# Top MLP rewritten as split float32r products, with operand halves kept in freed CIN tiles

A Trainium2 kernel in raw Bass, reviewed for correctness before it was run.

## The reference

~~~python
import numpy as np
import jax
import jax.numpy as jnp
def _softmax(x, axis=-1):
    return jax.nn.softmax(x, axis=axis)
def _gelu(x):
    return jax.nn.gelu(x, approximate=True)
def _silu(x):
    return jax.nn.silu(x)
def _sigmoid(x):
    return jax.nn.sigmoid(x)
def _layernorm(x, axis=-1, eps=1e-05):
    m = jnp.mean(x, axis=axis, keepdims=True)
    v = jnp.var(x, axis=axis, keepdims=True)
    return (x - m) / jnp.sqrt(v + eps)
def _scatter_add(tgt, idx, src, axis=0):
    return tgt.at[idx].add(src)
def _segment_sum(src, seg, n):
    return jax.ops.segment_sum(src, seg, n)
kernel_name = 'mk_dlrm_tower_d1_rec_r8_466c62'
def setup_inputs(seed: int=0):
    np.random.seed(seed)
    _w = jnp.asarray
    def _rec_inputs():
        import jax
        import jax.numpy as jnp
        _tk = jax.random.key(seed)
        dense_ctx = jax.random.normal(jax.random.fold_in(_tk, 190), (512, 16), jnp.float32)
        ids = jnp.stack([jax.random.randint(jax.random.fold_in(_tk, 200 + f), (512,), 0, v, jnp.int32) for f, v in enumerate([125000, 125000, 125000, 1000, 12500, 12500, 1250, 12500, 1250, 1000, 1000, 1000, 12500, 1250, 1250, 1250, 1000, 12500, 12500, 12500, 1250, 1250, 1250, 1250, 1000, 1250, 1250, 1000, 1000, 1250, 1250, 1250])], axis=1)
        tbl_0 = 0.05 * jax.random.normal(jax.random.fold_in(_tk, 500 + 0), (125000, 64), jnp.float32)
        tbl_1 = 0.05 * jax.random.normal(jax.random.fold_in(_tk, 500 + 1), (125000, 64), jnp.float32)
        tbl_2 = 0.05 * jax.random.normal(jax.random.fold_in(_tk, 500 + 2), (125000, 64), jnp.float32)
        tbl_3 = 0.05 * jax.random.normal(jax.random.fold_in(_tk, 500 + 3), (1000, 64), jnp.float32)
        tbl_4 = 0.05 * jax.random.normal(jax.random.fold_in(_tk, 500 + 4), (12500, 64), jnp.float32)
        tbl_5 = 0.05 * jax.random.normal(jax.random.fold_in(_tk, 500 + 5), (12500, 64), jnp.float32)
        tbl_6 = 0.05 * jax.random.normal(jax.random.fold_in(_tk, 500 + 6), (1250, 64), jnp.float32)
        tbl_7 = 0.05 * jax.random.normal(jax.random.fold_in(_tk, 500 + 7), (12500, 64), jnp.float32)
        tbl_8 = 0.05 * jax.random.normal(jax.random.fold_in(_tk, 500 + 8), (1250, 64), jnp.float32)
        tbl_9 = 0.05 * jax.random.normal(jax.random.fold_in(_tk, 500 + 9), (1000, 64), jnp.float32)
        tbl_10 = 0.05 * jax.random.normal(jax.random.fold_in(_tk, 500 + 10), (1000, 64), jnp.float32)
        tbl_11 = 0.05 * jax.random.normal(jax.random.fold_in(_tk, 500 + 11), (1000, 64), jnp.float32)
        tbl_12 = 0.05 * jax.random.normal(jax.random.fold_in(_tk, 500 + 12), (12500, 64), jnp.float32)
        tbl_13 = 0.05 * jax.random.normal(jax.random.fold_in(_tk, 500 + 13), (1250, 64), jnp.float32)
        tbl_14 = 0.05 * jax.random.normal(jax.random.fold_in(_tk, 500 + 14), (1250, 64), jnp.float32)
        tbl_15 = 0.05 * jax.random.normal(jax.random.fold_in(_tk, 500 + 15), (1250, 64), jnp.float32)
        tbl_16 = 0.05 * jax.random.normal(jax.random.fold_in(_tk, 500 + 16), (1000, 64), jnp.float32)
        tbl_17 = 0.05 * jax.random.normal(jax.random.fold_in(_tk, 500 + 17), (12500, 64), jnp.float32)
        tbl_18 = 0.05 * jax.random.normal(jax.random.fold_in(_tk, 500 + 18), (12500, 64), jnp.float32)
        tbl_19 = 0.05 * jax.random.normal(jax.random.fold_in(_tk, 500 + 19), (12500, 64), jnp.float32)
        tbl_20 = 0.05 * jax.random.normal(jax.random.fold_in(_tk, 500 + 20), (1250, 64), jnp.float32)
        tbl_21 = 0.05 * jax.random.normal(jax.random.fold_in(_tk, 500 + 21), (1250, 64), jnp.float32)
        tbl_22 = 0.05 * jax.random.normal(jax.random.fold_in(_tk, 500 + 22), (1250, 64), jnp.float32)
        tbl_23 = 0.05 * jax.random.normal(jax.random.fold_in(_tk, 500 + 23), (1250, 64), jnp.float32)
        tbl_24 = 0.05 * jax.random.normal(jax.random.fold_in(_tk, 500 + 24), (1000, 64), jnp.float32)
        tbl_25 = 0.05 * jax.random.normal(jax.random.fold_in(_tk, 500 + 25), (1250, 64), jnp.float32)
        tbl_26 = 0.05 * jax.random.normal(jax.random.fold_in(_tk, 500 + 26), (1250, 64), jnp.float32)
        tbl_27 = 0.05 * jax.random.normal(jax.random.fold_in(_tk, 500 + 27), (1000, 64), jnp.float32)
        tbl_28 = 0.05 * jax.random.normal(jax.random.fold_in(_tk, 500 + 28), (1000, 64), jnp.float32)
        tbl_29 = 0.05 * jax.random.normal(jax.random.fold_in(_tk, 500 + 29), (1250, 64), jnp.float32)
        tbl_30 = 0.05 * jax.random.normal(jax.random.fold_in(_tk, 500 + 30), (1250, 64), jnp.float32)
        tbl_31 = 0.05 * jax.random.normal(jax.random.fold_in(_tk, 500 + 31), (1250, 64), jnp.float32)
        _rk = jax.random.fold_in(_tk, 7)
        W_top1 = 0.0693375 * jax.random.normal(jax.random.fold_in(_tk, 801), (208, 512), jnp.float32)
        W_top2 = 0.0441942 * jax.random.normal(jax.random.fold_in(_tk, 802), (512, 256), jnp.float32)
        W_top3 = 0.0625 * jax.random.normal(jax.random.fold_in(_tk, 803), (256, 1), jnp.float32)
        b_top1 = jnp.zeros((512,), jnp.float32)
        b_top2 = jnp.zeros((256,), jnp.float32)
        return (dense_ctx, ids, tbl_0, tbl_1, tbl_2, tbl_3, tbl_4, tbl_5, tbl_6, tbl_7, tbl_8, tbl_9, tbl_10, tbl_11, tbl_12, tbl_13, tbl_14, tbl_15, tbl_16, tbl_17, tbl_18, tbl_19, tbl_20, tbl_21, tbl_22, tbl_23, tbl_24, tbl_25, tbl_26, tbl_27, tbl_28, tbl_29, tbl_30, tbl_31, W_top1, b_top1, W_top2, b_top2, W_top3)
    dense_ctx, ids, tbl_0, tbl_1, tbl_2, tbl_3, tbl_4, tbl_5, tbl_6, tbl_7, tbl_8, tbl_9, tbl_10, tbl_11, tbl_12, tbl_13, tbl_14, tbl_15, tbl_16, tbl_17, tbl_18, tbl_19, tbl_20, tbl_21, tbl_22, tbl_23, tbl_24, tbl_25, tbl_26, tbl_27, tbl_28, tbl_29, tbl_30, tbl_31, W_top1, b_top1, W_top2, b_top2, W_top3 = _rec_inputs()
    def _L0_rec_setup():
        import jax, jax.numpy as jnp
        import numpy as np
        FIELD = 32
        DIM = 64
        LAYER_SIZE = (128, 128)
        def _cin(x, weights, biases):
            B, F, D = x.shape
            hidden = x
            finals = []
            n_layers = len(weights)
            for i, (w, b) in enumerate(zip(weights, biases)):
                size = w.shape[0]
                z = jnp.einsum('bhd,bfd->bhfd', hidden, x).reshape(B, hidden.shape[1] * F, D)
                y = jnp.einsum('bcd,oc->bod', z, w) + b[None, :, None]
                y = jax.nn.relu(y)
                if i != n_layers - 1:
                    hidden, direct = (y[:, :size // 2, :], y[:, size // 2:, :])
                else:
                    direct = y
                finals.append(direct)
            return jnp.concatenate(finals, axis=1).sum(-1)
        key = jax.random.key(seed)
        ks = jax.random.split(key, 5)
        B = 512
        x = jax.random.normal(ks[0], (B, FIELD, DIM), dtype=jnp.float32)
        field_nums = [FIELD]
        params = {}
        for i, size in enumerate(LAYER_SIZE):
            in_ch = field_nums[-1] * field_nums[0]
            fan = 1.0 / np.sqrt(in_ch)
            params[f'w{i}'] = jax.random.uniform(ks[1 + 2 * i % 4], (size, in_ch), minval=-fan, maxval=fan, dtype=jnp.float32)
            params[f'b{i}'] = jax.random.uniform(ks[2 + 2 * i % 4], (size,), minval=-fan, maxval=fan, dtype=jnp.float32)
            field_nums.append(size // 2)
        return {'cin_inputs': x, 'w0': params['w0'], 'b0': params['b0'], 'w1': params['w1'], 'b1': params['b1']}
    _L0_rec_all = _L0_rec_setup()
    _L0_rec_in = {k: v for k, v in _L0_rec_all.items() if k in ('w0', 'b0', 'w1', 'b1')}
    del _L0_rec_all
    return {'dense_ctx': dense_ctx, 'ids': ids, 'tbl_0': tbl_0, 'tbl_1': tbl_1, 'tbl_2': tbl_2, 'tbl_3': tbl_3, 'tbl_4': tbl_4, 'tbl_5': tbl_5, 'tbl_6': tbl_6, 'tbl_7': tbl_7, 'tbl_8': tbl_8, 'tbl_9': tbl_9, 'tbl_10': tbl_10, 'tbl_11': tbl_11, 'tbl_12': tbl_12, 'tbl_13': tbl_13, 'tbl_14': tbl_14, 'tbl_15': tbl_15, 'tbl_16': tbl_16, 'tbl_17': tbl_17, 'tbl_18': tbl_18, 'tbl_19': tbl_19, 'tbl_20': tbl_20, 'tbl_21': tbl_21, 'tbl_22': tbl_22, 'tbl_23': tbl_23, 'tbl_24': tbl_24, 'tbl_25': tbl_25, 'tbl_26': tbl_26, 'tbl_27': tbl_27, 'tbl_28': tbl_28, 'tbl_29': tbl_29, 'tbl_30': tbl_30, 'tbl_31': tbl_31, 'W_top1': W_top1, 'b_top1': b_top1, 'W_top2': W_top2, 'b_top2': b_top2, 'W_top3': W_top3, 'L0_rec_w0': _L0_rec_in['w0'], 'L0_rec_b0': _L0_rec_in['b0'], 'L0_rec_w1': _L0_rec_in['w1'], 'L0_rec_b1': _L0_rec_in['b1']}
def reference(dense_ctx, ids, tbl_0, tbl_1, tbl_2, tbl_3, tbl_4, tbl_5, tbl_6, tbl_7, tbl_8, tbl_9, tbl_10, tbl_11, tbl_12, tbl_13, tbl_14, tbl_15, tbl_16, tbl_17, tbl_18, tbl_19, tbl_20, tbl_21, tbl_22, tbl_23, tbl_24, tbl_25, tbl_26, tbl_27, tbl_28, tbl_29, tbl_30, tbl_31, W_top1, b_top1, W_top2, b_top2, W_top3, L0_rec_w0, L0_rec_b0, L0_rec_w1, L0_rec_b1):
    import jax
    import jax.numpy as jnp
    def _L0_rec_ref(cin_inputs, w0, b0, w1, b1):
        import jax, jax.numpy as jnp
        import numpy as np
        FIELD = 32
        DIM = 64
        LAYER_SIZE = (128, 128)
        def _cin(x, weights, biases):
            B, F, D = x.shape
            hidden = x
            finals = []
            n_layers = len(weights)
            for i, (w, b) in enumerate(zip(weights, biases)):
                size = w.shape[0]
                z = jnp.einsum('bhd,bfd->bhfd', hidden, x).reshape(B, hidden.shape[1] * F, D)
                y = jnp.einsum('bcd,oc->bod', z, w) + b[None, :, None]
                y = jax.nn.relu(y)
                if i != n_layers - 1:
                    hidden, direct = (y[:, :size // 2, :], y[:, size // 2:, :])
                else:
                    direct = y
                finals.append(direct)
            return jnp.concatenate(finals, axis=1).sum(-1)
        return _cin(cin_inputs, [w0, w1], [b0, b1])
    e = jnp.stack([tbl_0[ids[:, 0]], tbl_1[ids[:, 1]], tbl_2[ids[:, 2]], tbl_3[ids[:, 3]], tbl_4[ids[:, 4]], tbl_5[ids[:, 5]], tbl_6[ids[:, 6]], tbl_7[ids[:, 7]], tbl_8[ids[:, 8]], tbl_9[ids[:, 9]], tbl_10[ids[:, 10]], tbl_11[ids[:, 11]], tbl_12[ids[:, 12]], tbl_13[ids[:, 13]], tbl_14[ids[:, 14]], tbl_15[ids[:, 15]], tbl_16[ids[:, 16]], tbl_17[ids[:, 17]], tbl_18[ids[:, 18]], tbl_19[ids[:, 19]], tbl_20[ids[:, 20]], tbl_21[ids[:, 21]], tbl_22[ids[:, 22]], tbl_23[ids[:, 23]], tbl_24[ids[:, 24]], tbl_25[ids[:, 25]], tbl_26[ids[:, 26]], tbl_27[ids[:, 27]], tbl_28[ids[:, 28]], tbl_29[ids[:, 29]], tbl_30[ids[:, 30]], tbl_31[ids[:, 31]]], axis=1)
    z = _L0_rec_ref(e, L0_rec_w0, L0_rec_b0, L0_rec_w1, L0_rec_b1)
    z = z.reshape(z.shape[0], -1)
    h = jnp.concatenate([z, dense_ctx], axis=1)
    h = jnp.maximum(h @ W_top1 + b_top1, 0.0)
    h = jnp.maximum(h @ W_top2 + b_top2, 0.0)
    y = h @ W_top3
    return y
_drawn_inputs = setup_inputs
def setup_inputs(seed=0):
    import zlib
    import numpy as np
    out = dict(_drawn_inputs(seed))
    spreads = {'b_top1': (0.0, 0.418), 'b_top2': (0.0, 0.1)}
    factors = {'tbl_0': 8.0,
     'tbl_1': 8.0,
     'tbl_2': 8.0,
     'tbl_3': 8.0,
     'tbl_4': 8.0,
     'tbl_5': 8.0,
     'tbl_6': 8.0,
     'tbl_7': 8.0,
     'tbl_8': 8.0,
     'tbl_9': 8.0,
     'tbl_10': 8.0,
     'tbl_11': 8.0,
     'tbl_12': 8.0,
     'tbl_13': 8.0,
     'tbl_14': 8.0,
     'tbl_15': 8.0,
     'tbl_16': 8.0,
     'tbl_17': 8.0,
     'tbl_18': 8.0,
     'tbl_19': 8.0,
     'tbl_20': 8.0,
     'tbl_21': 8.0,
     'tbl_22': 8.0,
     'tbl_23': 8.0,
     'tbl_24': 8.0,
     'tbl_25': 8.0,
     'tbl_26': 8.0,
     'tbl_27': 8.0,
     'tbl_28': 8.0,
     'tbl_29': 8.0,
     'tbl_30': 8.0,
     'tbl_31': 8.0,
     'L0_rec_w1': 6.603}
    for name, (base, spread) in spreads.items():
        noise = np.random.default_rng([zlib.crc32(name.encode()), seed]).standard_normal(out[name].shape)
        drawn = base * np.exp(spread * noise) if base else spread * noise
        out[name] = jnp.asarray(drawn.astype(out[name].dtype))
    for name, factor in factors.items():
        out[name] = (out[name] * factor).astype(out[name].dtype)
    return out
~~~

## The kernel before

This version passed the check below.

Parts that the change does not touch are left out, as marked.

~~~python
from contextlib import ExitStack
import concourse.bass as bass
from concourse import mybir
import numpy as np
F32 = mybir.dt.float32
F32R = mybir.dt.float32r
I32 = mybir.dt.int32
ALU = mybir.AluOpType
ACT = mybir.ActivationFunctionType
AX_X = mybir.AxisListType.X
P = 128
B, F, D = 512, 32, 64
H = 64
NC = B // P
NS = 8
N = NS * D
G = B // NS
GC = P // NS
T = 4
LAST = G - 1
REPEATS = 2
LAYER_2 = "ACBD"
HALF = dict(A=0, C=0, B=1, D=1)
SWAP = dict(A=0, C=1, B=0, D=1)
ZF, ZS = 5, 3
# ... lines 26 to 45 left out
FIRST_BATCHES = [(0, 0, 12), (0, 12, 12), (0, 24, 5), (0, 29, 3)]
PER_PERIOD = [[3] * 10 + [2], [2] * 16, [2] * 16]
LATER_BATCHES = [(c, sum(PER_PERIOD[c - 1][:i]), n) for c in range(1, NC) for i, n in enumerate(PER_PERIOD[c - 1])]
BATCHES = FIRST_BATCHES + LATER_BATCHES
BATCH_SEMS = 4
STORES = [sum(min(m, REPEATS) for b, _, m in BATCHES if b == c) for c in range(NC)]
# ... lines 52 to 59 left out
UNITS = [u for g in range(-1, G) for u in period(g)]
WHOLE = [u for u in UNITS if mode(u) == "F"]
SPLIT = [u for u in UNITS if mode(u) != "F"]
LOW = {m: [u for u in SPLIT if mode(u) == m] for m in "PV"}
NTH = {u: i + 1 for i, u in enumerate(UNITS)}
NTH_WHOLE = {u: i + 1 for i, u in enumerate(WHOLE)}
NTH_SPLIT = {u: i + 1 for i, u in enumerate(SPLIT)}
BANKED = [u for u in UNITS if through_bank(u)]
NTH_BANKED = {u: i + 1 for i, u in enumerate(BANKED)}
OWN = "PDE"
NTH_OWN = {u: i + 1 for name in OWN for i, u in enumerate(v for v in BANKED if v[0] == name)}
NTH_E = {u[1]: i + 1 for i, u in enumerate(v for v in UNITS if last_split(v))}
NTH_LAST_WHOLE = {u: i + 1 for i, u in enumerate(v for v in UNITS if last_whole(v))}
NTH_LOW = {u: i + 1 for m in "PV" for i, u in enumerate(LOW[m])}
WHOLE_NAMES = "PABCD"
SPLIT_NAMES = "ACB"
def slot(u):
    return (NTH[u] - 1) % ZF
def split_slot(u):
    return (NTH_SPLIT[u] - 1) % ZS
def pair_groups(q):
# ... lines 81 to 92 left out
def dlrm_tower(nc, dense_ctx, ids, tables, W_top1, b_top1, W_top2, b_top2, W_top3, w0, b0, w1, b1,
               eye, out):
    with ExitStack() as ctx:
        def sb(name, shape, dt=F32):
            return ctx.enter_context(nc.sbuf_tensor(name, shape, dt))
        def ps(name, shape):
            return ctx.enter_context(nc.psum_tensor(name, shape, F32))
        def sem(name):
            return ctx.enter_context(nc.semaphore(name))
# ... lines 102 to 117 left out
        zf = sb("zf", [P, ZF, T, N])
        zh = sb("zh", [P, ZS, T, N], F32R)
        zl = sb("zl", [P, ZS, T, N], F32R)
        zhB = sb("zhB", [P, len(OWN), N], F32R)
        zlB = sb("zlB", [P, len(OWN), N], F32R)
        zS = sb("zS", [P, N], F32R)
        zS_high = sb("zS_high", [P, N], F32R)
        dir1 = sb("dir1", [P, N])
        x32 = sb("x32", [P, N])
        x0_first = sb("x0_first", [P, N])
        zd = sb("zd", [P, B])
        zsum2 = sb("zsum2", [P, B])
        wt1a = sb("wt1a", [P, B])
        wt1b = sb("wt1b", [P, B])
        wt2 = sb("wt2", [P, 4, 256])
        sums1 = sb("sums1", [P, B // 2])
        spreads = sb("spreads", [P, T + 2, P])
# ... lines 135 to 139 left out
        wS = sb("wS", [P, 2, P], F32R)
        xd = [xs[:, 0:T], xs[:, T:2 * T]]
        xe = xs[:, 2 * T:3 * T]
        x0 = xs[:, 3 * T]
        xs_flat = xs[:].rearrange("p t n -> p (t n)")
        w0_twice = xs_flat[:, 0:2048]
        w0_ext = xs_flat[:, 2048:4096]
        w1_nat = xs_flat[:, 4096:6144]
        zf_flat = zf[:].rearrange("p a t n -> p (a t n)")
        w1_ext = zf_flat[:, 0:4096]
        sym = zf_flat[:, 4096:4096 + 512]
        sum16 = zf_flat[:, 4608:4608 + 16]
        sym16 = zf_flat[:, 4640:4640 + 128]
        w1_rot = zf_flat[:, 5120:5120 + 2048]
        emb_flat = emb[:].rearrange("p c f d -> p (c f d)")
        act1 = emb_flat[:, 0:2048].rearrange("p (m n) -> p m n", m=4)
        act2 = emb_flat[:, 2048:3072].rearrange("p (m n) -> p m n", m=2)
        yrow = emb_flat[0:1, 3072:3584]
        py1 = ps("py1", [P, N])
        pzB = ps("pzB", [P, N])
        py2 = ps("py2", [P, 2, N])
        hid = ps("hid", [P, 2, N])
        px0 = ps("px0", [P, N])
        pzS = ps("pzS", [P, N])
        banks = [py1[:], py2[:, 0], py2[:, 1], hid[:, 0], hid[:, 1]]
        top1 = [hid[:, 0], hid[:, 1], px0[:], py1[:]]
        top2 = [pzS[:], pzB[:]]
        xd_first = [py2[:, 0], py2[:, 1], hid[:, 0], hid[:, 1]]
        xt_first = pzB[:]
        x_dram = nc.dram_tensor("x_dram", [NC, REPEATS * F, P * D], F32, kind="Internal")
        ids_in, consts_in, top_in = sem("ids_in"), sem("consts_in"), sem("top_in")
        eye_in, w0_in, w1_in = sem("eye_in"), sem("w0_in"), sem("w1_in")
        gathered = [sem("gathered%d" % i) for i in range(BATCH_SEMS)]
        x_stored = [sem("x_stored%d" % c) for c in range(NC)]
        cleared, w0_doubled, w1_doubled, w_turned = sem("cleared"), sem("w0_doubled"), sem("w1_doubled"), sem("w_turned")
        w_high, w_low, s_low, dense_turned = sem("w_high"), sem("w_low"), sem("s_low"), sem("dense_turned")
        x0_in, xe_in = sem("x0_in"), sem("xe_in")
        x0_pair_in, xt_pair_in, xt_copied = sem("x0_pair_in"), sem("xt_pair_in"), sem("xt_copied")
        xd_in = [sem("xd_in0"), sem("xd_in1")]
        x0_ready = sem("x0_ready")
        turns_ready, x32_in, x32_last, x_spread = sem("turns_ready"), sem("x32_in"), sem("x32_last"), sem("x_spread")
        x32_cleared = sem("x32_cleared")
        x0_first_ready, first_tiles = sem("x0_first_ready"), sem("first_tiles")
        mult, hi, used_whole, used_split = sem("mult"), sem("hi"), sem("used_whole"), sem("used_split")
        used_last = sem("used_last")
        e_hi, e_lo, used_e = sem("e_hi"), sem("e_lo"), sem("used_e")
        lo = dict(V=sem("lo_v"), P=sem("lo_p"))
        bank_mult, bank_hi, bank_lo = sem("bank_mult"), sem("bank_hi"), sem("bank_lo")
        used_own = dict(P=sem("used_own_p"), D=sem("used_own_d"))
        s_mult, s_hi, s_lo = sem("s_mult"), sem("s_hi"), sem("s_lo")
        y1_ready, straight, swapped = sem("y1_ready"), sem("straight"), sem("swapped")
        dir1_ready, dir2_ready = sem("dir1_ready"), sem("dir2_ready")
        sum1_done, sum2_done, sums1_placed = sem("sum1_done"), sem("sum2_done"), sem("sums1_placed")
        top_mm, top_act = sem("top_mm"), sem("top_act")
        y_ready, y_out = sem("y_ready"), sem("y_out")
        def need_low(eng, u):
            eng.wait_ge(lo[mode(u)], NTH_LOW[u])
        def need_used(eng, u):
            if mode(u) == "F":
                eng.wait_ge(used_whole, NTH_WHOLE[u])
            else:
                eng.wait_ge(used_split, NTH_SPLIT[u])
        def bank_parts(u):
            if u[0] in OWN:
                return zhB[:, OWN.index(u[0])], zlB[:, OWN.index(u[0])]
            return zh[:, split_slot(u), 0], zl[:, split_slot(u), 0]
        def load_x32(eng, f, landed):
            eng.dma_start(x32[f:f + 1, :], emb[0:NS, 0, f, :]).then_inc(landed, 16)
        block = ctx.enter_context(nc.Block())
        @block.sync
        def _(sp):
            sp.dma_start(idx[:], ids.rearrange("(c p) f -> p c f", p=P)).then_inc(ids_in, 16)
            sp.dma_start(ident[:], eye).then_inc(eye_in, 16)
# ... lines 213 to 216 left out
            sp.dma_start(bias1[:], b1.rearrange("(p a) -> p a", a=1)).then_inc(consts_in, 16)
            sp.dma_start(wt1a[H:P, :], W_top1[0:H, :]).then_inc(top_in, 16)
            sp.dma_start(wt1b[:], W_top1[H:H + P, :]).then_inc(top_in, 16)
            sp.dma_start(wt2[:], W_top2.rearrange("(k p) n -> p k n", p=P)).then_inc(top_in, 16)
            sp.dma_start(wt3[:], W_top3.rearrange("(k p) n -> p (k n)", p=P), allow_slow_non_contiguous=True).then_inc(top_in, 16)
            sp.dma_start(bt1[:], b_top1.rearrange("(k p) -> p k", p=P), allow_slow_non_contiguous=True).then_inc(top_in, 16)
            sp.dma_start(bt2[:], b_top2.rearrange("(k p) -> p k", p=P), allow_slow_non_contiguous=True).then_inc(top_in, 16)
            sp.dma_start(dense[:], dense_ctx.rearrange("(c p) n -> p c n", p=P)).then_inc(top_in, 16)
            sp.wait_ge(cleared, 2)
            sp.dma_start(wt1a[0:16, :], W_top1[H + P:H + P + 16, :]).then_inc(top_in, 16)
            def store_batch(n):
                c, f, m = BATCHES[n]
# ... lines 229 to 312 left out
        @block.gpsimd
        def _(pool):
            pool.wait_ge(ids_in, 16)
            def gather(n, i):
                c, first, m = BATCHES[n]
# ... lines 318 to 320 left out
                if i == 0 and c >= 2:
                    pool.wait_ge(x_stored[c - 2], 16 * STORES[c - 2])
                if i == 0 and n >= BATCH_SEMS:
                    pool.wait_ge(gathered[n % BATCH_SEMS], gathered_count(n - BATCH_SEMS))
                pool.indirect_dma_start(
                    out=emb[:, c % 2, f, :], out_offset=None, in_=tables[f],
                    in_offset=bass.IndirectOffsetOnAxis(ap=idx[:, c, f:f + 1], axis=0),
                ).then_inc(gathered[n % BATCH_SEMS], 16)
            def low(u):
                if mode(u) != "P":
                    return
                s, q = slot(u), split_slot(u)
                pool.wait_ge(hi, NTH_SPLIT[u])
                first, end = 1 if through_bank(u) else 0, split_end(u)
                pool.tensor_tensor(zl[:, q, first:end], zf[:, s, first:end], zh[:, q, first:end].bitcast(F32), ALU.subtract).then_inc(lo["P"], 1)
            def low_e(g):
                if last_split(("D", g)):
                    pool.wait_ge(e_hi, NTH_E[g])
                    pool.tensor_tensor(zlB[:, 2], zf[:, slot(("D", g)), 3], zhB[:, 2].bitcast(F32), ALU.subtract).then_inc(e_lo, 1)
            for n, (_, _, m) in enumerate(FIRST_BATCHES):
                for i in range(m):
                    gather(n, i)
            for g in range(G):
                n = batch_of(g)
                low(("A", g))
                if n is not None:
                    gather(n, 0)
                low(("C", g))
                if n is not None:
                    gather(n, 1)
                low(("B", g))
                if n is not None:
                    gather(n, 2)
                low_e(g)
        @block.scalar
        def _(act):
            act.wait_ge(eye_in, 16)
            act.activation(turns[:].rearrange("p (a f) -> p a f", a=2), view(ident, 0, [[0, 2], [1, F]], F), ACT.Copy).then_inc(turns_ready, 1)
            act.wait_ge(turns_ready, 1)
            act.wait_ge(x32_cleared, 2)
            for n, (first, step) in enumerate([(0, 0)] + [(4 * t, 1) for t in range(T)] + [(16, 0)]):
                act.activation(spreads[0:F, n].rearrange("p (j i) -> p j i", i=F), view(turns, first, [[step, 4], [1, F]], F),
                               ACT.Copy).then_inc(turns_ready, 1)
            act.wait_ge(w1_in, 16)
            act.activation(w1_ext.rearrange("p (h a f) -> p h a f", a=2, f=F),
                           w1_nat.rearrange("p (h a f) -> p h a f", a=1, f=F)
                           .to_broadcast([P, H, 2, F]), ACT.Copy).then_inc(w1_doubled, 1)
            act.wait_ge(w1_doubled, 1)
            for half in range(2):
                for swap in range(2):
                    for u in range(2):
                        group = w1_rot[:, 512 * (2 * half + swap):512 * (2 * half + swap) + 512]
                        act.activation(group.rearrange("p (s u i) -> p s u i", u=2, i=F)[:, :, u],
                                       view(zf, F * (u ^ swap) * 2 * F + 16 * half + u, [[2, 8], [2 * F + 1, F]]),
                                       ACT.Copy).then_inc(w1_doubled, 1)
            for b, name in enumerate("PACBD"):
                act.wait_ge(w_turned, b + 1)
                if name in WHOLE_NAMES:
                    act.activation(wf[:, WHOLE_NAMES.index(name)].rearrange("p t n -> p (t n)"), banks[b], ACT.Copy).then_inc(w_high, 1)
                if name in SPLIT_NAMES:
                    act.activation(wh[:, SPLIT_NAMES.index(name)].rearrange("p t n -> p (t n)"), banks[b], ACT.Copy).then_inc(w_high, 1)
                if name in OWN:
                    act.activation(whB[:, OWN.index(name)], banks[b][:, 0:P], ACT.Copy).then_inc(w_high, 1)
                if name == "D":
                    act.activation(whB[:, 2], banks[b][:, 3 * P:4 * P], ACT.Copy).then_inc(w_high, 1)
            act.wait_ge(w_turned, 6)
            act.wait_ge(cleared, 7)
            for half in range(2):
                rows = slice(H * half, H * half + H)
                act.activation(wS[rows, half], pzS[rows, 0:P], ACT.Copy).then_inc(w_high, 1)
            act.wait_ge(consts_in, 32)
            def copy_x0(k):
                act.wait_ge(x0_in, 64 * k)
                if k >= 2:
                    act.wait_ge(mult, NTH["P", k - 1])
                act.activation(px0[:], x0, ACT.Copy).then_inc(x0_ready, 1)
            def high(u):
                if mode(u) == "F":
                    return
                s, q, i = slot(u), split_slot(u), NTH_SPLIT[u]
                act.wait_ge(mult, NTH[u])
                if i > ZS:
                    act.wait_ge(used_split, i - ZS)
                first, end = 1 if through_bank(u) else 0, split_end(u)
                act.activation(zh[:, q, first:end], zf[:, s, first:end], ACT.Copy).then_inc(hi, 1)
            def high_bank(u):
                if not through_bank(u):
                    return
                act.wait_ge(bank_mult, NTH_BANKED[u])
                if u[0] not in OWN:
                    act.wait_ge(used_split, NTH_SPLIT[u] - ZS)
                elif NTH_OWN[u] > 1:
                    act.wait_ge(used_own[u[0]], NTH_OWN[u] - 1)
                act.activation(bank_parts(u)[0], pzB[:], ACT.Copy).then_inc(bank_hi, 1)
            def high_e(g):
                if last_split(("D", g)):
                    act.wait_ge(mult, NTH["D", g])
                    if NTH_E[g] > 1:
                        act.wait_ge(used_e, NTH_E[g] - 1)
                    act.activation(zhB[:, 2], zf[:, slot(("D", g)), 3], ACT.Copy).then_inc(e_hi, 1)
            def copy_xt(q):
                act.wait_ge(xt_pair_in, 64 * q)
                act.wait_ge(s_lo, q)
                act.activation(pzS[:], xt_pair[:], ACT.Copy).then_inc(xt_copied, 1)
            def high_s(q):
                act.wait_ge(s_mult, q + 1)
                if q >= 1:
                    act.wait_ge(s_lo, q)
                act.activation(zS_high[:], pzS[:], ACT.Copy).then_inc(s_hi, 1)
            def finish_straight(k):
                act.wait_ge(y1_ready, k + 1)
                if k >= 1:
                    act.wait_ge(mult, NTH["B", k - 1])
                else:
                    act.wait_ge(w_low, 6)
                act.activation(hid[0:H, 0], py1[0:H], ACT.Relu, bias=bias0[0:H]).then_inc(straight, 1)
                act.activation(hid[H:P, 0], py1[0:H], ACT.Relu, bias=bias0[0:H]).then_inc(straight, 1)
            def finish_dir1(k):
                if k >= 2:
                    act.wait_ge(sum1_done, k // 2)
                half = slice(H * (k % 2), H * (k % 2) + H)
                act.activation(dir1[half, :], py1[H:P], ACT.Relu, bias=bias0[H:P]).then_inc(dir1_ready, 1)
            def place_sums_1(c):
                act.wait_ge(sum1_done, GC // 2 * (c + 1))
                for odd in range(2):
                    act.activation(view(zd, H * zd[:].ap[0][0] + P * c + NS * odd, [[2 * NS, GC // 2], [1, NS]], H),
                                   sums1[H * odd:H * odd + H, H * c:H * c + H].rearrange("p (j b) -> p j b", b=NS),
                                   ACT.Copy).then_inc(sums1_placed, 1)
            def finish_swapped(k):
                if k >= 1:
                    act.wait_ge(mult, NTH["D", k - 1])
                act.activation(hid[0:F, 1], py1[F:H], ACT.Relu, bias=bias0[F:H]).then_inc(swapped, 1)
                act.activation(hid[F:H, 1], py1[0:F], ACT.Relu, bias=bias0[0:F]).then_inc(swapped, 1)
                act.wait_ge(swapped, 3 * k + 2)
                act.activation(hid[H:P, 1], hid[0:H, 1], ACT.Copy).then_inc(swapped, 1)
            def finish_2(g):
                need_used(act, closing(g))
                act.activation(py2[:, g % 2], py2[:, g % 2], ACT.Relu, bias=bias1[:]).then_inc(dir2_ready, 1)
            for n in range(2):
                _, f, m = FIRST_BATCHES[n]
# ... lines 461 to 469 left out
            act.wait_ge(x_spread, 1)
            act.activation(x0_first[:], px0[:], ACT.Copy).then_inc(x0_first_ready, 1)
            high_s(0)
            copy_x0(1)
# ... lines 474 to 486 left out
                        copy_x0(g + 2)
                if g % 2 and g + 2 < G:
                    copy_xt(g // 2 + 2)
                high(("C", g))
                high_bank(("C", g))
                if g % GC == GC - 1:
                    place_sums_1(g // GC)
                if g >= 1:
                    finish_2(g - 1)
                if g == 0:
                    finish_straight(1)
                high(("B", g))
                if g + 1 < G:
                    if g > 0:
                        finish_straight(g + 1)
                    high_bank(("D", g))
                    finish_dir1(g + 1)
                    finish_swapped(g + 1)
            finish_2(LAST)
            for m in range(4):
                act.wait_ge(top_mm, m + 1)
                act.activation(act1[:, m], top1[m], ACT.Relu, bias=bt1[:, m:m + 1]).then_inc(top_act, 1)
            for m in range(2):
                act.wait_ge(top_mm, 4 + m + 1)
                act.activation(act2[:, m], top2[m], ACT.Relu, bias=bt2[:, m:m + 1]).then_inc(top_act, 1)
            act.wait_ge(top_mm, 7)
            act.activation(yrow, py2[0:1, 0], ACT.Copy).then_inc(y_ready, 1)
        @block.vector
        def _(dve):
            dve.memset(wt1a[0:H], 0.0).then_inc(cleared, 1)
            dve.memset(zd[0:H], 0.0).then_inc(cleared, 1)
            dve.memset(x32[:], 0.0).then_inc(x32_cleared, 1)
            dve.memset(spreads[:], 0.0).then_inc(x32_cleared, 1)
            dve.wait_ge(w0_in, 32)
            dve.tensor_copy(w0_ext.rearrange("p (h a f) -> p h a f", a=2, f=F),
                            w0_twice[:, 0:1024].rearrange("p (h a f) -> p h a f", a=1, f=F)
                            .to_broadcast([P, F, 2, F])).then_inc(w0_doubled, 1)
            dve.wait_ge(w0_doubled, 1)
            straight_w = view(xs, 2048, [[1, 16], [2 * F + 1, F]])
            crossed_w = view(xs, 0, [[F, 16], [F + 1, F]])
            dve.tensor_tensor(sym.rearrange("p (r i) -> p r i", i=F), straight_w, crossed_w, ALU.add).then_inc(w0_doubled, 1)
            dve.wait_ge(w0_doubled, 2)
            dve.tensor_copy(sym[:, 0:F], view(xs, 2048, [[2 * F + 1, F]])).then_inc(w0_doubled, 1)
            dve.tensor_tensor(sum16, view(xs, 2048 + 16, [[2 * F + 1, 16]]),
                              view(xs, 2048 + 16 * (2 * F + 1) + 16, [[2 * F + 1, 16]]), ALU.add).then_inc(w0_doubled, 1)
            dve.wait_ge(w0_doubled, 4)
            dve.tensor_copy(pair16[:, 0], sum16).then_inc(w0_doubled, 1)
            dve.wait_ge(w0_doubled, 5)
            dve.tensor_tensor(pair16[:, 1], sum16, pair16[:, 0].bitcast(F32), ALU.subtract).then_inc(w0_doubled, 1)
            dve.wait_ge(w0_doubled, 6)
            pair16_twice = pair16[:].bitcast(F32).rearrange("p (a w) n -> p a (w n)", a=1).to_broadcast([P, 2, F])
# ... lines 538 to 542 left out
            done = 0
            for b, name in enumerate("PACBD"):
                done += (name in WHOLE_NAMES) + (name in SPLIT_NAMES) + (name in OWN) + (name == "D")
                if name in OWN:
                    dve.wait_ge(w_high, done)
                    dve.tensor_tensor(wlB[:, OWN.index(name)], banks[b][:, 0:P], whB[:, OWN.index(name)].bitcast(F32),
                                      ALU.subtract).then_inc(w_low, 1)
                if name == "D":
                    dve.tensor_tensor(wlB[:, 2], banks[b][:, 3 * P:4 * P], whB[:, 2].bitcast(F32), ALU.subtract).then_inc(w_low, 1)
                if name in SPLIT_NAMES:
                    q = SPLIT_NAMES.index(name)
                    dve.wait_ge(w_high, done)
                    dve.tensor_tensor(wl[:, q].rearrange("p t n -> p (t n)"), banks[b],
                                      wh[:, q].rearrange("p t n -> p (t n)").bitcast(F32), ALU.subtract).then_inc(w_low, 1)
            dve.wait_ge(w_high, done + 2)
            dve.wait_ge(dense_turned, 1)
            dve.wait_ge(cleared, 7)
            dve.tensor_copy(zd[0:16], px0[0:16]).then_inc(s_low, 1)
            dve.wait_ge(w_turned, 6)
            def products(u):
# ... lines 563 to 616 left out
            def low_s(q):
                dve.wait_ge(s_hi, q + 1)
                if q >= 1:
                    dve.wait_ge(y1_ready, 2 * q - 1)
                dve.scalar_tensor_tensor(zS[:], pzS[:], low_rows[:], zS_high[:].bitcast(F32), ALU.mult, ALU.subtract).then_inc(s_lo, 1)
            def low_bank(u):
                if not through_bank(u):
                    return
                dve.wait_ge(bank_hi, NTH_BANKED[u])
                high_part, low_part = bank_parts(u)
                dve.tensor_tensor(low_part, pzB[:], high_part.bitcast(F32), ALU.subtract).then_inc(bank_lo, 1)
            def low(u):
                if mode(u) != "V":
                    return
                s, q = slot(u), split_slot(u)
                dve.wait_ge(hi, NTH_SPLIT[u])
                dve.tensor_tensor(zl[:, q], zf[:, s], zh[:, q].bitcast(F32), ALU.subtract).then_inc(lo["V"], 1)
            def sum_1(j):
                dve.wait_ge(dir1_ready, 2 * j + 2)
                dve.tensor_reduce(sums1[:, NS * j:NS * j + NS], dir1[:].rearrange("p (b d) -> p b d", d=D),
                                  AX_X, ALU.add).then_inc(sum1_done, 1)
            def sum_2(g):
                dve.wait_ge(dir2_ready, g + 1)
                dve.tensor_reduce(zsum2[:, NS * g:NS * g + NS], py2[:, g % 2].rearrange("p (b d) -> p b d", d=D),
                                  AX_X, ALU.add).then_inc(sum2_done, 1)
            products(("P", 0))
            products_s(0)
            low_s(0)
            for g in range(G):
                products(("A", g))
                low_bank(("D", g - 1))
                if g % 2:
                    sum_1(g // 2)
                if g + 1 < G:
                    products(("P", g + 1))
                    if g % 2 == 0:
                        products_s(g // 2 + 1)
                products(("C", g))
                if g + 1 < G:
                    if g % 2 == 0:
                        low_s(g // 2 + 1)
                products(("B", g))
                low_bank(("C", g))
                if g >= 1:
                    sum_2(g - 1)
                low(("C", g))
                products(("D", g))
            sum_2(LAST)
        @block.tensor
        def _(pe):
            pe.wait_ge(eye_in, 16)
            pe.wait_ge(w0_doubled, 8)
            for t in range(T * 5):
                if t >= T and t % T == 0:
                    pe.wait_ge(w1_doubled, 1 + 2 * (t // T))
                src = sym[:, P * t:P * t + P] if t < T else w1_rot[:, P * (t - T):P * (t - T) + P]
                tr = pe.transpose(banks[t // T][:, P * (t % T):P * (t % T) + P], src, ident[:])
                if t % T == T - 1:
                    tr.then_inc(w_turned, 1)
            pe.transpose(pzS[:, 0:P], sym16, ident[:]).then_inc(w_turned, 1)
            pe.wait_ge(top_in, 16 * 8)
            for c in range(NC):
                tr = pe.transpose(px0[0:16, P * c:P * c + P], dense[:, c, :], ident[:])
            tr.then_inc(dense_turned, 1)
            def bank(u):
                return py1[:] if u[0] == "P" else py2[:, u[1] % 2]
            def main(u):
# ... lines 684 to 688 left out
                if name == "A" and g >= 2:
                    pe.wait_ge(sum2_done, g - 1)
                if mode(u) == "F":
                    ends = name != "P" and closing(g) == u
# ... lines 693 to 696 left out
                    for h in range(first_tile, T - 1 if last_split(u) else T):
                        if u == ("P", 0) and h < T - 1:
                            pe.wait_ge(first_tiles, h + 1)
                        elif u == ("P", 0):
                            pe.wait_ge(mult, 1)
                        mm = pe.matmul(y, wf[:, w, h], zf[:, s, h], start=first and h == first_tile, stop=ends and h == T - 1)
                    mm.then_inc(used_whole, 1)
                else:
                    q, w = split_slot(u), SPLIT_NAMES.index(name)
                    pe.wait_ge(hi, NTH_SPLIT[u])
                    for h in range(1, T + 1) if through_bank(u) else range(split_end(u)):
                        if h == T:
                            h = 0
                            pe.wait_ge(bank_hi, NTH_BANKED[u])
                        pe.matmul(y, wh[:, w, h], zh[:, q, h], start=first and h == 0, stop=False)
                        pe.matmul(y, wl[:, w, h], zh[:, q, h], start=False, stop=False)
                    if last_whole(u):
                        pe.matmul(y, wf[:, WHOLE_NAMES.index(name), T - 1], zf[:, s, T - 1], start=False, stop=False).then_inc(used_last, 1)
            def late(u):
                name, g = u
                if mode(u) == "F":
                    return
                q, w, y, ends = split_slot(u), SPLIT_NAMES.index(name), bank(u), closing(g) == u
                need_low(pe, u)
                if through_bank(u):
                    pe.wait_ge(bank_lo, NTH_BANKED[u])
                for h in range(split_end(u)):
                    mm = pe.matmul(y, wh[:, w, h], zl[:, q, h], start=False, stop=ends and h == T - 1)
                mm.then_inc(used_split, 1)
            def main_own(u):
                if through_bank(u):
                    i = OWN.index(u[0])
                    pe.wait_ge(bank_hi, NTH_BANKED[u])
                    pe.matmul(bank(u), whB[:, i], zhB[:, i], start=False, stop=False)
                    pe.matmul(bank(u), wlB[:, i], zhB[:, i], start=False, stop=False)
            def late_own(u):
                if through_bank(u):
                    i = OWN.index(u[0])
                    pe.wait_ge(bank_lo, NTH_BANKED[u])
                    pe.matmul(bank(u), whB[:, i], zlB[:, i], start=False, stop=False).then_inc(used_own[u[0]], 1)
            def split_e(g):
                if last_split(("D", g)):
                    pe.wait_ge(e_hi, NTH_E[g])
                    pe.matmul(bank(("D", g)), whB[:, 2], zhB[:, 2], start=False, stop=False)
                    pe.matmul(bank(("D", g)), wlB[:, 2], zhB[:, 2], start=False, stop=False)
                    pe.wait_ge(e_lo, NTH_E[g])
                    pe.matmul(bank(("D", g)), whB[:, 2], zlB[:, 2], start=False, stop=False).then_inc(used_e, 1)
            def tail(k):
                q, half = pair_of(k)
                pe.wait_ge(s_lo, q + 1)
                pe.matmul(py1[:], wS[:, half], zS[:], start=False, stop=True).then_inc(y1_ready, 1)
            def top_1_begin(m):
                cols = slice(P * m, P * m + P)
                pe.matmul(top1[m], wt1a[:, cols], zd[:], start=True, stop=False)
            def top_1_end(m):
                pe.matmul(top1[m], wt1b[:, P * m:P * m + P], zsum2[:], start=False, stop=True).then_inc(top_mm, 1)
            pe.wait_ge(s_low, 1)
            pe.wait_ge(w_low, 6)
            def warm_up(n, bank):
                for i in range(n):
                    pe.matmul(bank, wf[:, 0, i % T], wf[:, 1].rearrange("p t n -> p (t n)"), start=True, stop=True)
            pe.wait_ge(turns_ready, 1 + T + 2)
            pe.wait_ge(gathered[2], gathered_count(2))
            warm_up(4, py1[:])
            pe.wait_ge(x32_in, 16 * (2 * NS + 5))
            pe.wait_ge(x32_last, 16 * 3)
            for n, y in enumerate([px0[:]] + xd_first + [xt_first]):
                pe.matmul(y, spreads[:, n], x32[:], start=True, stop=True).then_inc(x_spread, 1)
            main(("P", 0))
            tail(0)
            warm_up(3, pzB[:])
            for g in range(G):
                main(("A", g))
                if g >= 1:
                    late_own(("D", g - 1))
                    split_e(g - 1)
                    late(("B", g - 1))
                if g + 1 < G:
                    main(("P", g + 1))
                    main_own(("P", g + 1))
                    late_own(("P", g + 1))
                    tail(g + 1)
                late(("A", g))
                main(("C", g))
                for name in "DB" if g == 0 else "BD":
                    main((name, g))
                late(("C", g))
                main_own(("D", g))
            late(("B", LAST))
            pe.wait_ge(mult, len(UNITS))
            pe.wait_ge(dir1_ready, G)
            pe.wait_ge(sums1_placed, 2 * NC)
            pe.wait_ge(bank_lo, len(BANKED))
            for m in range(4):
                top_1_begin(m)
            pe.wait_ge(sum2_done, G)
            for m in range(4):
                top_1_end(m)
            for m in range(2):
                for k in range(4):
                    if m == 0:
                        pe.wait_ge(top_act, k + 1)
                    mm = pe.matmul(top2[m], wt2[:, k, P * m:P * m + P], act1[:, k], start=k == 0, stop=k == 3)
                mm.then_inc(top_mm, 1)
            for k in range(2):
                pe.wait_ge(top_act, 4 + k + 1)
                mm = pe.matmul(py2[0:1, 0], wt3[:, k:k + 1], act2[:, k], start=k == 0, stop=k == 1)
            mm.then_inc(top_mm, 1)
_SMALL = ["W_top1", "b_top1", "W_top2", "b_top2", "W_top3", "L0_rec_w0", "L0_rec_b0", "L0_rec_w1", "L0_rec_b1"]
_INS = ["dense_ctx", "ids"] + ["tbl_%d" % f for f in range(F)] + _SMALL
def kernel(**inputs):
    import concourse.bacc as _bacc
    from concourse.bass_utils import run_bass_kernel_spmd as _run
    nc = _bacc.Bacc("TRN2", target_bir_lowering=False, num_devices=1)
    arrays, args = {}, {}
    given = {name: np.ascontiguousarray(inputs[name]) for name in _INS}
    given["eye"] = np.eye(P, dtype=np.float32)
    for name, a in given.items():
        arrays["in_" + name] = a
        args[name] = nc.dram_tensor("in_" + name, a.shape, mybir.dt.from_np(a.dtype), kind="ExternalInput").ap()
    out = nc.dram_tensor("out_0", (B, 1), F32, kind="ExternalOutput").ap()
    dlrm_tower(nc, args["dense_ctx"], args["ids"], [args["tbl_%d" % f] for f in range(F)],
               *[args[name] for name in _SMALL], args["eye"], out)
    r = _run(nc, [arrays], core_ids=[0])
    return r.results[0]["out_0"]
~~~

## The change

The first two layers of the top MLP stop using plain fp32 matmuls. Each operand is cut into a float32r high part and a float32r remainder, and three products (high·high, low·high, high·low) replace each fp32 product. The halves of `wt1a`, `wt1b`, `wt2`, `zd`, `zsum2` and `act1` live in `zh`/`zl` slots and in `zS`/`zS_high`, which the CIN loop no longer needs, so no SBUF is added. ScalarE makes the high parts, GpSimd the low parts of the weights and `zd`, and VectorE the low parts of `zsum2` and `act1`, so that much of the preparation runs beside the last CIN period.

~~~diff
--- before.py
+++ after.py
@@ -154,8 +154,16 @@
         emb_flat = emb[:].rearrange("p c f d -> p (c f d)")
         act1 = emb_flat[:, 0:2048].rearrange("p (m n) -> p m n", m=4)
         act2 = emb_flat[:, 2048:3072].rearrange("p (m n) -> p m n", m=2)
         yrow = emb_flat[0:1, 3072:3584]
+        of_b, of_a, of_c = split_slot(("B", LAST - 1)), split_slot(("A", LAST)), split_slot(("C", LAST))
+        high_flat, low_flat = zh[:, of_b].rearrange("p t n -> p (t n)"), zl[:, of_b].rearrange("p t n -> p (t n)")
+        wt1a_high, wt1b_high, wt1a_low, wt1b_low = high_flat[:, 0:B], high_flat[:, B:2 * B], low_flat[:, 0:B], low_flat[:, B:2 * B]
+        wt2_high = high_flat[:, 2 * B:4 * B].rearrange("p (k n) -> p k n", k=4)
+        wt2_low = low_flat[:, 2 * B:4 * B].rearrange("p (k n) -> p k n", k=4)
+        zd_high, zd_low = zS[:], zS_high[:]
+        zsum2_high, zsum2_low = zh[:, of_c, 0], zl[:, of_c, 0]
+        act1_high, act1_low = zh[:, of_a], zl[:, of_a]
         py1 = ps("py1", [P, N])
         pzB = ps("pzB", [P, N])
         py2 = ps("py2", [P, 2, N])
         hid = ps("hid", [P, 2, N])
@@ -190,8 +198,11 @@
         y1_ready, straight, swapped = sem("y1_ready"), sem("straight"), sem("swapped")
         dir1_ready, dir2_ready = sem("dir1_ready"), sem("dir2_ready")
         sum1_done, sum2_done, sums1_placed = sem("sum1_done"), sem("sum2_done"), sem("sums1_placed")
         top_mm, top_act = sem("top_mm"), sem("top_act")
+        top_high, top_low = sem("top_high"), sem("top_low")
+        zsum2_hi, zsum2_lo = sem("zsum2_hi"), sem("zsum2_lo")
+        act1_full, act1_hi, act1_lo = sem("act1_full"), sem("act1_hi"), sem("act1_lo")
         y_ready, y_out = sem("y_ready"), sem("y_out")
         def need_low(eng, u):
             eng.wait_ge(lo[mode(u)], NTH_LOW[u])
         def need_used(eng, u):
@@ -351,8 +362,12 @@
                 low(("B", g))
                 if n is not None:
                     gather(n, 2)
                 low_e(g)
+            top_parts = [(wt1a_low, wt1a[:], wt1a_high), (zd_low, zd[:], zd_high), (wt1b_low, wt1b[:], wt1b_high), (wt2_low, wt2[:], wt2_high)]
+            for i, (low_part, whole, high_part) in enumerate(top_parts):
+                pool.wait_ge(top_high, i + 1)
+                pool.tensor_tensor(low_part, whole, high_part.bitcast(F32), ALU.subtract).then_inc(top_low, 1)
         @block.scalar
         def _(act):
             act.wait_ge(eye_in, 16)
             act.activation(turns[:].rearrange("p (a f) -> p a f", a=2), view(ident, 0, [[0, 2], [1, F]], F), ACT.Copy).then_inc(turns_ready, 1)
@@ -501,12 +516,20 @@
                         finish_straight(g + 1)
                     high_bank(("D", g))
                     finish_dir1(g + 1)
                     finish_swapped(g + 1)
+            act.wait_ge(top_in, 16 * 8)
+            act.wait_ge(used_split, NTH_SPLIT["B", LAST - 1])
+            act.wait_ge(y1_ready, G)
+            act.wait_ge(sums1_placed, 2 * NC)
+            for high_part, whole in ((wt1a_high, wt1a[:]), (zd_high, zd[:]), (wt1b_high, wt1b[:]), (wt2_high, wt2[:])):
+                act.activation(high_part, whole, ACT.Copy).then_inc(top_high, 1)
             finish_2(LAST)
+            act.wait_ge(sum2_done, G)
+            act.activation(zsum2_high, zsum2[:], ACT.Copy).then_inc(zsum2_hi, 1)
             for m in range(4):
                 act.wait_ge(top_mm, m + 1)
-                act.activation(act1[:, m], top1[m], ACT.Relu, bias=bt1[:, m:m + 1]).then_inc(top_act, 1)
+                act.activation(act1_high[:, m], top1[m], ACT.Relu, bias=bt1[:, m:m + 1]).then_inc(act1_hi, 1)
             for m in range(2):
                 act.wait_ge(top_mm, 4 + m + 1)
                 act.activation(act2[:, m], top2[m], ACT.Relu, bias=bt2[:, m:m + 1]).then_inc(top_act, 1)
             act.wait_ge(top_mm, 7)
@@ -661,8 +684,17 @@
                     sum_2(g - 1)
                 low(("C", g))
                 products(("D", g))
             sum_2(LAST)
+            dve.wait_ge(zsum2_hi, 1)
+            dve.tensor_tensor(zsum2_low, zsum2[:], zsum2_high.bitcast(F32), ALU.subtract).then_inc(zsum2_lo, 1)
+            dve.wait_ge(top_in, 16 * 8)
+            for m in range(4):
+                dve.wait_ge(top_mm, m + 1)
+                dve.tensor_scalar(act1[:, m], top1[m], bt1[:, m:m + 1], 0.0, ALU.add, ALU.max).then_inc(act1_full, 1)
+                dve.wait_ge(act1_full, m + 1)
+                dve.wait_ge(act1_hi, m + 1)
+                dve.tensor_tensor(act1_low[:, m], act1[:, m], act1_high[:, m].bitcast(F32), ALU.subtract).then_inc(act1_lo, 1)
         @block.tensor
         def _(pe):
             pe.wait_ge(eye_in, 16)
             pe.wait_ge(w0_doubled, 8)
@@ -744,13 +776,12 @@
             def tail(k):
                 q, half = pair_of(k)
                 pe.wait_ge(s_lo, q + 1)
                 pe.matmul(py1[:], wS[:, half], zS[:], start=False, stop=True).then_inc(y1_ready, 1)
-            def top_1_begin(m):
-                cols = slice(P * m, P * m + P)
-                pe.matmul(top1[m], wt1a[:, cols], zd[:], start=True, stop=False)
-            def top_1_end(m):
-                pe.matmul(top1[m], wt1b[:, P * m:P * m + P], zsum2[:], start=False, stop=True).then_inc(top_mm, 1)
+            def split_products(y, w_high, w_low, x_high, x_low, begin, end):
+                pe.matmul(y, w_high, x_high, start=begin, stop=False)
+                pe.matmul(y, w_low, x_high, start=False, stop=False)
+                return pe.matmul(y, w_high, x_low, start=False, stop=end)
             pe.wait_ge(s_low, 1)
             pe.wait_ge(w_low, 6)
             def warm_up(n, bank):
                 for i in range(n):
@@ -786,21 +817,33 @@
             pe.wait_ge(mult, len(UNITS))
             pe.wait_ge(dir1_ready, G)
             pe.wait_ge(sums1_placed, 2 * NC)
             pe.wait_ge(bank_lo, len(BANKED))
+            pe.wait_ge(top_low, 2)
             for m in range(4):
-                top_1_begin(m)
-            pe.wait_ge(sum2_done, G)
+                cols = slice(P * m, P * m + P)
+                split_products(top1[m], wt1a_high[:, cols], wt1a_low[:, cols], zd_high, zd_low, True, False)
+            pe.wait_ge(top_low, 4)
+            pe.wait_ge(zsum2_lo, 1)
             for m in range(4):
-                top_1_end(m)
+                cols = slice(P * m, P * m + P)
+                split_products(top1[m], wt1b_high[:, cols], wt1b_low[:, cols], zsum2_high, zsum2_low, False, True).then_inc(top_mm, 1)
             for m in range(2):
+                cols = slice(P * m, P * m + P)
                 for k in range(4):
                     if m == 0:
-                        pe.wait_ge(top_act, k + 1)
-                    mm = pe.matmul(top2[m], wt2[:, k, P * m:P * m + P], act1[:, k], start=k == 0, stop=k == 3)
+                        pe.wait_ge(act1_hi, k + 1)
+                    pe.matmul(top2[m], wt2_high[:, k, cols], act1_high[:, k], start=k == 0, stop=False)
+                    pe.matmul(top2[m], wt2_low[:, k, cols], act1_high[:, k], start=False, stop=False)
+            for m in range(2):
+                cols = slice(P * m, P * m + P)
+                for k in range(4):
+                    if m == 0:
+                        pe.wait_ge(act1_lo, k + 1)
+                    mm = pe.matmul(top2[m], wt2_high[:, k, cols], act1_low[:, k], start=False, stop=k == 3)
                 mm.then_inc(top_mm, 1)
             for k in range(2):
-                pe.wait_ge(top_act, 4 + k + 1)
+                pe.wait_ge(top_act, k + 1)
                 mm = pe.matmul(py2[0:1, 0], wt3[:, k:k + 1], act2[:, k], start=k == 0, stop=k == 1)
             mm.then_inc(top_mm, 1)
 _SMALL = ["W_top1", "b_top1", "W_top2", "b_top2", "W_top3", "L0_rec_w0", "L0_rec_b0", "L0_rec_w1", "L0_rec_b1"]
 _INS = ["dense_ctx", "ids"] + ["tbl_%d" % f for f in range(F)] + _SMALL
~~~

## The check

The check is the build for the chip, then a run in the instruction-level simulator with its race detector on. The run must end, and the outputs must be finite and agree with the reference within bounds. The ways it can end:

A. it passes
B. a data race: two accesses to the same memory (SBUF, PSUM or DRAM) that nothing orders, a PSUM bank conflict among them
C. a semaphore race: a wait that different increments can meet, or an increment or clear that is not ordered with a wait and can change what the wait sees
D. deadlock or hang: instructions wait on each other for ever, whether the build finds the cycle, the simulator stops, or the run times out
E. NaN or inf turns up in an output or on the way
F. wrong values: finite, but they differ from the reference by more than the check allows
G. a read of memory that was never written or still holds another tile's data, or an access out of bounds
H. the build refuses the kernel: no space, an operand or instruction that the hardware rules do not allow, or a check of the builder such as low-precision accumulation
I. the chip stops the program with an error

## The review, before the run

**PSUM reads of `top1[m]` (least trusted).** In the old kernel only ScalarE read these banks. Two engines now read each one.
- ScalarE: `act.wait_ge(top_mm, m + 1)`, then `act.activation(act1_high[:, m], top1[m], ACT.Relu, ...)`.
- VectorE: `dve.wait_ge(top_mm, m + 1)`, then `dve.tensor_scalar(act1[:, m], top1[m], ...)`.

Both are released by the same increment and nothing orders one against the other. The wait that does relate them, `dve.wait_ge(act1_hi, m + 1)`, stands after the `tensor_scalar`, so it guards only the subtraction.

For m = 0 the overlap is practically certain. ScalarE has finished `zsum2_high` and VectorE has finished `zsum2_low`, so both sit waiting for `top_mm` to reach 1. Each then reads all 128 partitions and 512 columns of `hid[:, 0]`.

The Trainium skill's PSUM page says that a ScalarE read and a VectorE read of one bank and quadrant at the same time collide, reads against reads included. The older code always serialises such pairs. `low_bank` waits for `bank_hi`, `low_s` waits for `s_hi`, and the weight remainders wait for `w_high`. Moving the `act1_hi` wait ahead of the `tensor_scalar` would close the gap.

**`zh`/`zl` slot `of_b`.** ScalarE overwrites it after `act.wait_ge(used_split, NTH_SPLIT["B", LAST - 1])`. That increment is on the last PE read of both halves. GpSimd writes `zl` only after `top_high`. This is safe provided ("B", LAST) is a whole unit, because a split one would take the same slot (three split units later, ZS = 3). The definition of `mode` is not shown, but the choice of LAST - 1 implies it.

**Slots `of_c` and `of_a`.** `zsum2_high` follows `finish_2(LAST)` and `sum2_done`. `finish_2` waits for the closing unit, which cannot precede the late pass of ("C", LAST). `act1_high` and `act1_low` follow `top_mm`, which the PE increments after its last read of A. The three units are consecutive split units, so the slots differ.

**`zS`, `zS_high`.** `act.wait_ge(y1_ready, G)` covers all 64 tails, hence the last PE read of `zS`. The VectorE read of `zS_high` precedes `s_lo`, which precedes that tail. GpSimd writes `zS_high` after `top_high` reaches 2. Safe.

**Sources.** `top_in` receives eight DMAs, and 16 * 8 needs all of them. `zd` is covered by `sums1_placed` at 2 * NC = 8; its dense rows and cleared rows are ordered through the PE. No unwritten rows enter a product.

**`act1` over `emb`.** VectorE now writes it. Stores from `emb` precede the loads that its products depended on, so it is ordered.

**Counts.** `top_high` is 4 and `top_low` is 4. `act1_hi`, `act1_full` and `act1_lo` are 4 each. `top_mm` is 4 + 2 + 1 = 7. `top_act` is now 2, and its wait was changed to `k + 1`. Each new semaphore has one incrementing engine.

**Deadlock.** ScalarE's new waits on `used_split` and `y1_ready` are met by `late(("B", LAST-1))` and `tail(LAST)`, both ahead of the PE's new waits. The chain of `finish_2`, `sum_2`, `zsum2_hi`, `zsum2_lo` and PE has no cycle.

**Accumulation and later banks.** Every top group has its own bank, and only its first matmul has `start`. Replacing the `sum2_done` wait with `zsum2_lo` still orders the final use of `py2[:, 0]`. `pzS` and `pzB` are finished with by then.

**Shapes and numerics.** The `wt2` halves take 1024 of 2048 columns as 4 × 256. All operands are written as F32R and subtracted through `.bitcast(F32)`, as elsewhere. Only low·low is dropped. The VectorE add and max match ScalarE's biased Relu closely.

The remaining question is whether the detector counts two reads of one bank as a conflict. The hardware rule does.

Chances: A 0.29, B 0.61, C 0.02, D 0.02, E 0.01, F 0.02, G 0.01, H 0.02, I 0.00.
Forecast: B.

## The result

The version failed with a data race.

~~~text
PsumBankConflict: PSUM bank conflict (core 0): Activation READ(hid) and the earlier DVE READ(hid) both use PSUM bank 4, partitions 0-31, and nothing orders them: the earlier instruction is DVE instruction #809 and engine Activation is only synchronized with DVE instructions through #808. Two engines may not access one 2048-byte PSUM bank within the same 32-partition quadrant at the same time, reads included and whether or not their bytes overlap (here partitions 0-127 on DVE and 0-127 on Activation): the bank is one single-ported RAM per partition and the hardware does not arbitrate. On trn2 the NEFF runs to completion and NRT reports TRAINIUM_NC_ERROR_TYPE_PSUM_COLLISION (NRT_EXEC_COMPLETED_WITH_ERR, code 1004), a colliding read can return corrupted data and a colliding Activation or DVE write is mostly dropped; measured for every pairing of a PE write, an Activation read or write and a DVE read or write in one block, clean across quadrants and across banks. Order the two with a semaphore wait, or put them on different banks. (neuron-cc's scheduler fences such pairs, in a pass concourse does not run; Tile serializes the accesses to each PSUM bank.)
Prior Instruction I-6733 : DVE TensorScalarPtr wait:S[top_mm]>=1 out=[dt.float32@emb_set:[[4096, 128], [1, 512]]] in=[dt.float32@hid_set:[[1024, 128], [1, 512]], dt.float32@bt1_set:[[4, 128], [1, 1]], 0] op0=AluOpType.add reverse0=False op1=AluOpType.max reverse1=False apply_transpose=False is_tensor_scalar_addr=False is_scalar_tensor_tensor=False is_tensor_tensor_scan=False negate_second_output=False  update:S[act1_full]++1
Current Instruction I-4715 : ACT Activation wait:S[top_mm]>=1 out=[dt.float32r@zh_set+2048:[[6144, 128], [1, 512]]] in=[dt.float32@hid_set:[[1024, 128], [1, 512]], dt.float32@bt1_set:[[4, 128], [1, 1]], 1, 0] func=ActivationFunctionType.Relu  update:S[act1_hi]++1
~~~

## The repair

A later version passed the same check. Against the failing version:

~~~diff
--- before.py
+++ after.py
@@ -521,20 +521,20 @@
             act.wait_ge(used_split, NTH_SPLIT["B", LAST - 1])
             act.wait_ge(y1_ready, G)
             act.wait_ge(sums1_placed, 2 * NC)
             for high_part, whole in ((wt1a_high, wt1a[:]), (zd_high, zd[:]), (wt1b_high, wt1b[:]), (wt2_high, wt2[:])):
                 act.activation(high_part, whole, ACT.Copy).then_inc(top_high, 1)
             finish_2(LAST)
             act.wait_ge(sum2_done, G)
             act.activation(zsum2_high, zsum2[:], ACT.Copy).then_inc(zsum2_hi, 1)
             for m in range(4):
-                act.wait_ge(top_mm, m + 1)
-                act.activation(act1_high[:, m], top1[m], ACT.Relu, bias=bt1[:, m:m + 1]).then_inc(act1_hi, 1)
+                act.wait_ge(act1_full, m + 1)
+                act.activation(act1_high[:, m], act1[:, m], ACT.Copy).then_inc(act1_hi, 1)
             for m in range(2):
                 act.wait_ge(top_mm, 4 + m + 1)
                 act.activation(act2[:, m], top2[m], ACT.Relu, bias=bt2[:, m:m + 1]).then_inc(top_act, 1)
             act.wait_ge(top_mm, 7)
             act.activation(yrow, py2[0:1, 0], ACT.Copy).then_inc(y_ready, 1)
         @block.vector
         def _(dve):
             dve.memset(wt1a[0:H], 0.0).then_inc(cleared, 1)
             dve.memset(zd[0:H], 0.0).then_inc(cleared, 1)
@@ -682,24 +682,25 @@
                 low_bank(("C", g))
                 if g >= 1:
                     sum_2(g - 1)
                 low(("C", g))
                 products(("D", g))
             sum_2(LAST)
             dve.wait_ge(zsum2_hi, 1)
             dve.tensor_tensor(zsum2_low, zsum2[:], zsum2_high.bitcast(F32), ALU.subtract).then_inc(zsum2_lo, 1)
             dve.wait_ge(top_in, 16 * 8)
-            for m in range(4):
-                dve.wait_ge(top_mm, m + 1)
-                dve.tensor_scalar(act1[:, m], top1[m], bt1[:, m:m + 1], 0.0, ALU.add, ALU.max).then_inc(act1_full, 1)
-                dve.wait_ge(act1_full, m + 1)
-                dve.wait_ge(act1_hi, m + 1)
-                dve.tensor_tensor(act1_low[:, m], act1[:, m], act1_high[:, m].bitcast(F32), ALU.subtract).then_inc(act1_lo, 1)
+            for m in range(5):
+                if m < 4:
+                    dve.wait_ge(top_mm, m + 1)
+                    dve.tensor_scalar(act1[:, m], top1[m], bt1[:, m:m + 1], 0.0, ALU.add, ALU.max).then_inc(act1_full, 1)
+                if m >= 1:
+                    dve.wait_ge(act1_hi, m)
+                    dve.tensor_tensor(act1_low[:, m - 1], act1[:, m - 1], act1_high[:, m - 1].bitcast(F32), ALU.subtract).then_inc(act1_lo, 1)
         @block.tensor
         def _(pe):
             pe.wait_ge(eye_in, 16)
             pe.wait_ge(w0_doubled, 8)
             for t in range(T * 5):
                 if t >= T and t % T == 0:
                     pe.wait_ge(w1_doubled, 1 + 2 * (t // T))
                 src = sym[:, P * t:P * t + P] if t < T else w1_rot[:, P * (t - T):P * (t - T) + P]
                 tr = pe.transpose(banks[t // T][:, P * (t % T):P * (t % T) + P], src, ident[:])
~~~

## Which parts matter

Each of these was run through the same check:

- only the part of the repair at lines 530 to 531 (from `act.wait_ge(top_mm, m + 1)`) of the failing version: passed the check
- only the part of the repair at lines 691 to 696 (from `for m in range(4):`) of the failing version: failed with a data race, as before

## Why

The fault is a pair of unordered reads of one PSUM bank by two engines. ScalarE runs `act.wait_ge(top_mm, m + 1)` and then reads `top1[m]` into `act1_high[:, m]`. VectorE runs `dve.wait_ge(top_mm, m + 1)` and then reads the same `top1[m]` into `act1[:, m]`.

Both instructions in the message carry `wait:S[top_mm]>=1`. Since the wait value is m + 1, both belong to trip m = 0, where `top1[0]` is `hid[:, 0]`. Each reads 128 partitions and 512 fp32 columns, which is the whole 2048-byte bank in all four quadrants.

The order of events for that trip is as follows.
1. VectorE writes `zsum2_low` and increments `zsum2_lo`.
2. The PE waits for `zsum2_lo`, finishes the group for m = 0 and increments `top_mm`.
3. That one increment releases both readers.

Through the PE, ScalarE therefore knows that VectorE has finished `zsum2_low`, and nothing later. In code order the next VectorE compute instruction is the `tensor_scalar` on `top1[0]`. This fits the words "only synchronized with DVE instructions through #808", with the conflicting read at #809.

In the other direction, `dve.wait_ge(act1_hi, m + 1)` does relate the engines. It stands after the `tensor_scalar`, however, so within a trip it orders only the subtraction after ScalarE's read.

The ScalarE part of the repair removes the fault. `act.wait_ge(act1_full, m + 1)` makes ScalarE wait for the completed `tensor_scalar`. The new source `act1[:, m]` with `ACT.Copy` is in SBUF, so `top1[m]` has VectorE as its only reader. The check passed with this part alone. It is a cure, because the second access to the bank is gone. It is not merely a change that the checker cannot see.

The product keeps its meaning. `act1_low` was already `act1` minus `act1_high`, and the high part is now rounded from that same `act1`. The counts stay at four each for `act1_full`, `act1_hi` and `act1_lo`. With the original VectorE loop there is no cycle. VectorE increments `act1_full` before it waits for `act1_hi`, and in this loop ScalarE waits only for `act1_full`.

The VectorE part of the repair, `for m in range(5):` with the subtraction delayed by one trip, has nothing to do with the fault. Run alone it failed with a data race as before, since both engines still read `top1[m]` after the same `top_mm` value. It lets VectorE read the next bank before it waits for ScalarE's copy.

This part also drops `dve.wait_ge(act1_full, m + 1)`. Together with the ScalarE part that wait is redundant, because `act1_hi` reaching m then implies that `act1_full` has reached m. Without the ScalarE part, `act1_hi` says nothing about `act1`.

Another cure would be to keep both PSUM reads and move `dve.wait_ge(act1_hi, m + 1)` ahead of the `tensor_scalar`. ScalarE waits for nothing from VectorE inside that loop, so no cycle would arise (not run).

The evidence leaves some things open. The printed message covers m = 0 only. Trips 1 to 3 have the same unordered pair in the code, but no message shows them. The text of the failure with the VectorE part alone is not printed. No run shows what values the failing version would have produced.

## On a chip

Yes, it would very likely do harm: one increment releases both engines onto the same bank. The Trainium skill's PSUM page reports that ScalarE and VectorE reads that overlap on one bank and quadrant raise `PSUM_COLLISION` (status 1004), with colliding reads mostly returning wrong data. The tool message names the same error and says that a colliding read can return corrupted data; no chip run of this kernel is shown.

## The review in hindsight

The review was right in place, trip and letter. The deciding step was to list the readers of `top1[m]` after the change and ask what orders them. It found that both waits are met by the same `top_mm` increment, and that `dve.wait_ge(act1_hi, m + 1)` "stands after the `tensor_scalar`, so it guards only the subtraction". It also applied the rule that two reads can collide, where a search for writers alone would have found nothing.

One sentence is too wide: "In the old kernel only ScalarE read these banks." That holds for the top-layer results in them, but VectorE did read the physical banks earlier. For example, `dve.tensor_copy(zd[0:16], px0[0:16])` reads `px0`, and the weight remainders read `banks[b]`, which include `py1` and `hid`. The slip does not touch the conclusion.

The review could only infer that ("B", LAST) is a whole unit, because `mode` is not shown. The repaired version passed with the same slot reuse, so no race from that reuse was reported.

## What to carry to other kernels

When a change gives a PSUM result a second consumer on another engine, treat the two reads as a pair that needs an order, just as if one were a write. A common wait on the producer's semaphore orders each reader after the producer, but it does not order the readers against each other. Check that the semaphore which relates the readers is waited for before the second read and not only before a later instruction. Alternatively, let one engine evacuate the bank and have the other read the SBUF copy behind a wait on that evacuation, as the repair did.
